# A change to a kernel

A Trainium2 kernel in raw Bass. Each change is traced through the code before it is run; then its result is given, and at the end why.

## The inputs

From the reference program:

~~~python
kernel_name = 'mk_flamingo_gated_d2_seqx_r4_36c070'
~~~

The reference program's inputs, by name, type and shape:

~~~text
x: float32 [8, 256, 512]
ctx_2048: float32 [8, 256, 512]
g_xattn: float32 [2]
g_ffn: float32 [2]
L0_ffn_w_gate_up: float32 [4096, 512]
L0_ffn_w_proj: float32 [512, 2048]
L1_xattn_q_w: float32 [512, 512]
L1_xattn_q_b: float32 [512]
L1_xattn_k_w: float32 [512, 512]
L1_xattn_k_b: float32 [512]
L1_xattn_v_w: float32 [512, 512]
L1_xattn_v_b: float32 [512]
L1_xattn_k_img_w: float32 [512, 512]
L1_xattn_k_img_b: float32 [512]
L1_xattn_v_img_w: float32 [512, 512]
L1_xattn_v_img_b: float32 [512]
L1_xattn_o_w: float32 [512, 512]
L1_xattn_o_b: float32 [512]
L1_xattn_norm_q_w: float32 [512]
L1_xattn_norm_k_w: float32 [512]
L1_xattn_norm_k_img_w: float32 [512]
L1_ffn_w_norm: float32 [512]
L1_ffn_w_gv: float32 [4096, 512]
L1_ffn_w_out: float32 [512, 2048]
~~~

## The kernel

This version passes the check below. Parts that the changes do not touch are left out, as marked.

~~~python
from collections import namedtuple
from contextlib import ExitStack
import concourse.bass as bass
from concourse import mybir
ALU = mybir.AluOpType
ACT = mybir.ActivationFunctionType
F32 = mybir.dt.float32
BF16 = mybir.dt.bfloat16
F16 = mybir.dt.float16
U16T = mybir.dt.uint16
AX_X = mybir.AxisListType.X
P = 128
D = 512
KD = D // P
HID = 2048
KH = HID // P
NB = 8
S = 256
TB = S // P
NT = NB * TB
NH = 16
DH = D // NH
HH = NH // 2
NG = NH // 4
HV = DH + 1
TRI = S + P
SCALE = float(DH) ** -0.5
W_COLS = KD * 2 * HID + KH * D
UP_AT = KD * 2 * HID
W_STEP = W_COLS // NB
UNIT = W_STEP // 3
LN_EPS = 1e-5
MAGIC = 1.5 * 2.0 ** 23
NEG = -1e30
Sems = namedtuple("Sems", """
    ld_cst ld_gc ld_x0 ld_x1 ld_kt0 ld_kt1 ld_rv0 ld_rv1 ld_w00 ld_w01 ld_w02 ld_w1a ld_w1b ld_wk ld_wk2 ld_wv ld_sel ld_wqo ld_kb ld_row ld_wn
# ... lines 37 to 43 stand in the diff
    c_pv c_pvr c_pjq c_qss c_qinv c_qn c_qt c_qtr c_po c_xo c_const c_vb c_vo c_vor c_bias c_xb
    d_st d_line d_hw d_xr d_tq d_q d_sv d_qt d_g d_gu d_sg d_u d_so d_tu d_u16 d_ut d_last d_lasta d_lastv d_y d_res
""".split())
# ... lines 47 to 49 left out
    def up(self):
        self.n += 1
        return self.sem, 1
    def now(self):
        return self.sem, self.n
class Ring:
    def __init__(self, banks, order):
        self.banks, self.order = banks, order
        assert len(order) % len(banks) == 0
        self.index = {o[0]: k for k, o in enumerate(order) if o}
    def bank(self, name):
        return self.banks[self.index[name] % len(self.banks)]
    def freed(self, name, turn):
        k = self.index[name]
        while True:
            k -= len(self.banks)
            if k < 0:
                k += len(self.order)
                turn -= 1
            if self.order[k]:
                _, sem, n, j, late = self.order[k]
                if turn - late in range(NB):
                    return sem, n * (turn - late) + j + 1
                if turn < -1:
                    return sem, 0
class Places:
    def __init__(self, raised):
        self.raised, self.at, self.last = raised, {}, {}
    def put(self, bank, name, batch):
        sem, n, j, _ = self.raised[name]
        self.at[name, batch] = (bank,) + self.last[bank]
        self.last[bank] = (sem, n * batch + j + 1)
    def turn(self, turn, orders):
        for bank, names in zip((4, 5, 6, 7), orders):
            for name in names.split():
                batch = turn - self.raised[name][3]
                if batch in range(NB) and (name, batch) not in self.at:
                    self.put(bank, name, batch)
# ... lines 88 to 105 left out
def as16(bank, dt):
    return bank.bitcast(dt)
def doubled(v):
    return bass.AP(tensor=v.tensor, offset=v.offset, ap=[v.ap[0], (0, 2), v.ap[1]])
def corners(bank):
    return bank[:, 0:2 * S].rearrange("p (a b) -> p a b", a=2)[:, :, 0:P]
def strip(bank, m):
    return corners(bank)[:, :, m * DH:(m + 1) * DH]
def build(nc, x, ctx, ctxT, gates, w0, w1, wkv, wqo, vec, wnorm, wqk, cols, cst, masks, selq, selc, out):
    with ExitStack() as stack:
        def sb(name, shape, dt):
            return stack.enter_context(nc.sbuf_tensor(name, shape, dt))
        X = sb("X", [P, NT * D], F32)
        W0 = sb("W0", [P, W_COLS], BF16)
        W1 = sb("W1", [P, W_COLS], BF16)
        ARENA = sb("ARENA", [P, 20416], F32)
        KEEP = [("identf", (P,), F32), ("identb", (P,), BF16), ("ones", (DH,), F32), ("gate", (4,), F32), ("tgate", (4,), F32),
                ("minus_half", (4,), F32), ("abs_sum", (24,), F32), ("scl", (24,), F32), ("wscale", (4,), F32), ("mv", (2, 2), F32),
                ("stats", (2, 6), F32), ("ve", (2,), F32), ("rstd", (2,), F32), ("mean", (2,), F32), ("ss", (3, 8), F32),
                ("sm", (3, 4), F32), ("selc", (4, P), BF16), ("trip", (P,), BF16), ("row", (D,), F32), ("qbias", (D,), BF16), ("cols", (12,), F32),
                ("nqk", (4,), F32), ("mvd", (2, 2), F32), ("statsd", (2, 6), F32), ("rstdd", (2,), F32), ("ri", (2,), F32), ("slope", (2,), F32),
                ("shift", (2,), F32), ("smd", (4, 2), F32), ("sv", (2, 2), F32), ("warm", (2,), F32), ("wmax", (16,), F32), ("hs", (4,), F32), ("yv", (2,), F32), ("yi", (2,), F32), ("um", (2, 4), F32), ("so", (2, 2), F32)]
        keep, kept = views(ARENA, KEEP)
# ... lines 129 to 133 left out
        bufA = area(rest, [("wkv", (2, KD * D), F32), ("xn", (TB, D), F32), ("QT", (2 * KD, S), F32), ("KT", (2 * KD, S), F32),
                           ("RV", (2 * TB, D), F32), ("PT", (8, TRI), F32), ("OT", (KD, S), F32), ("tmp", (TB, D), F32), ("kv", (2, D), F32),
                           ("block", (P,), BF16), ("maskS", (4, P), BF16), ("maskT", (4, P), BF16), ("selq", (2, P), BF16), ("count", (2, DH), F32),
                           ("NM", (TB, NH), F32), ("MHL", (2 * TB, P), BF16), ("MTA", (2, S), BF16), ("rec", (TB, NH), F32)])
        w1f = W1[:, :].bitcast(F32)
        scrA = area(w1f, [("raw0", (3, UNIT), F32), ("raw1", (2, UNIT), F32), ("a", (4, UNIT), BF16), ("sg", (4, UNIT), BF16),
                          ("s", (3, UNIT), BF16), ("t", (UNIT,), BF16), ("m", (UNIT,), BF16),
                          ("SS", (2, S), F32)])
        pre = area(W0[:, :].bitcast(F32), [("cst", (2 * P,), F32), ("masks", (8 * P,), F32), ("selq", (2 * P,), F32), ("selc", (4 * P,), F32)])
        below, CT = rest[:, 0:rest.free_size() - KD * S], rest[:, rest.free_size() - KD * S:].rearrange("p (k s) -> p k s", k=KD)
        bufB = area(below, [("wqo", (2, KD * D), F32), ("xn", (TB, D), F32), ("XT", (4, KD * S), F16), ("SG", (2, D), F32), ("h", (3, D), F32),
# ... lines 145 to 147 left out
        w0f = W0[:, :].bitcast(F32)
        bufW = area(w0f, [("K", (TB, D), F32), ("KT", (2 * KD, S), F32), ("QT", (2 * KD, S), F32), ("V", (TB, D), F32),
                          ("u", (TB, HID), F32), ("planes", (2 * KD, S), U16T), ("wqk", (D,), F32)])
        bufW.update({n + "16": v for n, v in area(w0f, [("K", (TB, 2 * D), U16T), ("KT", (2 * KD, 2 * S), U16T), ("QT", (2 * KD, 2 * S), U16T)]).items()})
# ... lines 152 to 154 left out
        bufC = area(below, [("wqo", (2, KD * D), F32), ("F", (TB, D), F32), ("xn", (TB, D), F32), ("PT", (8, 2 * S), F32), ("OT", (KD, S), F32),
                            ("UT", (KH * P,), BF16), ("U16", (HID,), BF16), ("q16", (TB, D), BF16), ("QQ", (TB, D), BF16), ("SG", (2, D), F32),
                            ("h", (TB, D), F32), ("K0", (TB, D), F32), ("sq", (D,), BF16), ("NM", (TB, NH), F32)])
        bufC.update(area(bufC["K0"].rearrange("p a b -> p (a b)"), [("wn", (D,), F32), ("rec", (S,), F32), ("MT", (S,), BF16),
                                                                          ("MHL", (TB, P), BF16)]))
        bufC.update({n + "16": v for n, v in area(below, [("wqo", (2, KD * D), F32), ("F", (TB, 2 * D), U16T), ("xn", (TB, 2 * D), U16T)]).items()})
        CT16 = CT.rearrange("p k s -> p (k s)").bitcast(U16T).rearrange("p (k s) -> p k s", k=KD)
# ... lines 162 to 167 stand in the diff
        by_bank = (2, 3, 0, 1)
        def scores_of(first):
            return [(f"sc{g}", s.a_scr, 4, g, late) for g in (first, first + 1)]
# ... lines 171 to 187 stand in the diff
        for j in range(8):
            raised[f"g{j}"], raised[f"v{j}"] = (s.d_sg, 8, j, 3), (s.d_u, 8, j, 3)
        for g in range(NG):
# ... lines 191 to 215 left out
        for turn in range(3, NB):
# ... lines 217 to 255 left out
        def half(n):
# ... lines 257 to 259 left out
        def sync_program(sp):
# ... lines 261 to 275 left out
            def load_w0(n):
                if n < 3 * NB:
                    sp.wait_ge(s.a_sg, max(0, n - 2))
                    sp.dma_start(scrA["raw0"][:, n % 3, :], w0[:, n * UNIT:(n + 1) * UNIT]
                                 ).then_inc((s.ld_w00, s.ld_w01, s.ld_w02)[n % 3], 16)
            def load_w1(n):
                if n < 3 * NB:
                    sp.wait_ge(s.a_abs, max(0, n - 1))
                    sp.dma_start(scrA["raw1"][:, n % 2, :], w1[:, n * UNIT:(n + 1) * UNIT]).then_inc((s.ld_w1a, s.ld_w1b)[n % 2], 16)
            def store_kv(b, i):
                n = 4 * b + i
                if i < TB:
                    sp.wait_ge(s.a_kb, TB * b + i + 1)
                else:
                    sp.wait_ge(s.a_kvr, n + 1)
                sp.dma_start(kv_store[b, i // 2, i % 2, :, :], staged(b, i)).then_inc((s.st_kv0, s.st_kv1)[n % 2], 16)
            load_keys(0)
            sp.dma_start(bufA["wkv"][:, 0, 0:2 * D], wkv[:, 0:2 * D]).then_inc(s.ld_wk, 16)
            sp.dma_start(keep["row"], vec[:, 0:D]).then_inc(s.ld_kb, 16)
            sp.dma_start(bufA["wkv"][:, 0, 2 * D:KD * D], wkv[:, 2 * D:KD * D]).then_inc(s.ld_wk2, 16)
# ... lines 296 to 300 left out
            sp.dma_start(bufA["wkv"][:, 1, :], wkv[:, KD * D:2 * KD * D]).then_inc(s.ld_wv, 16)
# ... lines 302 to 343 left out
            sp.wait_ge(s.a_kv, 4 * NB)
            sp.dma_start(bufB["wqo"].rearrange("p a b -> p (a b)"), wqo).then_inc(s.ld_wqo, 16)
            sp.wait_ge(s.a_ot, 3 * NB)
            sp.wait_ge(s.a_abs, 3 * NB)
# ... lines 348 to 350 left out
            for n in range(3 * NB):
# ... lines 352 to 359 left out
                sp.dma_start(bufB["raw"][:, n % 2, :], w1[:, n * UNIT:(n + 1) * UNIT]).then_inc((s.ld_w1a, s.ld_w1b)[n % 2], 16)
# ... lines 361 to 364 left out
            def turn_planes(src, done):
                sp.dma_start_transpose(bufW["planes"].rearrange("p a b -> p (a b)").rearrange("p (n s) -> p n s", s=P),
                                       src.rearrange("p a b -> p (a b)")).then_inc(done, 16)
# ... lines 368 to 401 left out
            def store_halves(d, t):
                sp.wait_ge(s.st_out1, 16 * d)
                for n in range(2):
                    sp.wait_ge(s.d_res, TB * d + t + n + 1)
                    sp.dma_start(out[d * TB + t, :, half(n)], xt_of(d, t)[:, half(n)]).then_inc(s.st_out1, 16)
# ... lines 407 to 453 left out
        def tensor_program(pe):
# ... lines 455 to 458 left out
            def part(v, j):
                return v[j * DH:(j + 1) * DH]
            def a_mask(to, mask):
                for m in range(4):
                    for j in range(4):
                        one = part(keep["identb"], j)[:, j * DH:(j + 1) * DH]
                        pe.matmul(strip(to[j], m), part(mask, j)[:, m, :], doubled(one), start=(m == 0), stop=False, skip_group_check=True)
            def a_scores(b, g):
                QT, KT = (bufA[n][:, b % 2 * KD + g, :] for n in ("QT", "KT"))
                pe.wait_ge(s.a_xtr, 2 * b + 2)
                pe.wait_ge((s.ld_kt0, s.ld_kt1)[b % 2], 16 * (b // 2 + 1))
                if (b, g) == (0, 0):
# ... lines 471 to 476 stand in the diff
                for t in range(TB):
                    for j in range(4):
                        mm = pe.matmul(banks[j][:, t * P:t * P + (t + 1) * P], part(QT, j)[:, t * P:(t + 1) * P], part(KT, j)[:, 0:(t + 1) * P],
                                       start=False, stop=(t == 1), skip_group_check=True)
                mm.then_inc(s.a_sc, 1)
            def a_max_turn(turn, b, half):
                pe.wait_ge(*ringA[0].freed(f"mt{half}", turn))
                pe.wait_ge(s.a_mhl, 2 * b + half + 1)
                bank = as16(banks[0], BF16)
                for t in range(TB):
                    mm = pe.transpose(bank[:, t * P:(t + 1) * P], bufA["MHL"][:, 2 * half + t, :], keep["identb"])
                mm.then_inc(s.a_mt, 1)
            def a_probs(b, g):
                QT, KT = (bufA[n][:, b % 2 * KD + g, :] for n in ("QT", "KT"))
                SEL, MT = bufA["selq"][:, g % 2, :], bufA["MTA"][:, g // 2, :]
                pe.wait_ge(s.a_mtr, 2 * b + g // 2 + 1)
                if (b, g) == (0, 0):
# ... lines 494 to 499 stand in the diff
                a_mask(banks[4:8], bufA["maskT"])
                for kb in range(TB):
                    at, q0 = kb * S, kb * P
                    for j in range(4):
                        pe.matmul(banks[4 + j][:, at:at + S - q0], part(KT, j)[:, q0:q0 + P], part(QT, j)[:, q0:S], start=False, stop=False,
                                  skip_group_check=True)
                for kb in range(TB):
                    at, q0 = kb * S, kb * P
                    for j in by_bank:
                        mm = pe.matmul(banks[4 + j][:, at:at + S - q0], part(SEL, j), part(MT, j)[:, q0:S], start=False, stop=True,
                                       skip_group_check=True)
                        if kb == 1:
                            mm.then_inc(s.a_st, 1)
            def a_weigh(turn, b, half):
                RV = bufA["RV"][:, b % 2 * TB:(b % 2 + 1) * TB, :]
                pv = banks[4]
                pe.wait_ge(*ringA[4].freed(f"pv{half}", turn))
                pe.wait_ge((s.ld_rv0, s.ld_rv1)[b % 2], 16 * (b // 2 + 1))
                pe.wait_ge(s.a_ex, 16 * b + 8 * half + 8)
                for n in range(2):
                    for kb in range(TB):
                        at, q0 = kb * S, kb * P
                        for j in range(4):
                            c = (2 * half + n) * P + j * DH
                            mm = pe.matmul(part(pv, j)[:, n * S + q0:(n + 1) * S], RV[:, kb, c:c + DH], bufA["PT"][:, 4 * n + j, at:at + S - q0],
                                           start=(kb == 0), stop=(kb == 1), skip_group_check=True)
                mm.then_inc(s.a_pv, 1)
            def a_sum(turn, b, half):
                total = banks[5]
                pe.wait_ge(s.a_ex, 16 * b + 8 * half + 8)
                pe.wait_ge(*ringA[5].freed(f"sum{half}", turn))
                for n in range(2):
                    for kb in range(TB):
                        at, q0 = kb * S, kb * P
                        for j in range(4):
                            mm = pe.matmul(part(total, j)[:, q0:S], bufA["count"][:, n, :], bufA["PT"][:, 4 * n + j, at:at + S - q0],
                                           start=(kb == 0 and n == 0), stop=(kb == 1 and n == 1), skip_group_check=True)
                mm.then_inc(s.a_sum, 1)
            def a_turn_sums(turn, b):
                if b < NB - 1:
                    pe.wait_ge(*ringA[1].freed("ot2", turn))
                pe.wait_ge(s.a_sumr, 2 * b + 2)
                turned(banks[1 if b < NB - 1 else 5], [scrA["SS"][:, half, t * P:(t + 1) * P] for half in range(2) for t in range(TB)],
                       keep["identf"]).then_inc(s.a_ot, 1)
            def a_turn_out(turn, b):
                pe.wait_ge(s.a_pvr, 2 * b + 2)
                for t in range(TB):
                    pe.wait_ge(*ringA[6 + t].freed(f"ot{t}", turn))
                    turned(banks[6 + t], [bufA["OT"][:, g, t * P:(t + 1) * P] for g in range(NG)], keep["identf"]).then_inc(s.a_ot, 1)
            def a_turn_x(turn, f):
                for t in range(TB):
                    pe.wait_ge(*ringA[6 + t].freed(f"xt{t}", turn))
                    pe.wait_ge(s.a_xn, 2 * f + t + 1)
                    turned(banks[6 + t], [bufA["xn"][:, t, k * P:(k + 1) * P] for k in range(KD)], keep["identf"]).then_inc(s.a_xt, 1)
            def a_project(turn, b, i, ks=range(KD)):
                what, t = i // TB, i % TB
                at = bank_of_kv(b, i)
                bank = banks[at]
# ... lines 558 to 563 stand in the diff
                    if not what and k == 2:
                        pe.wait_ge(s.ld_wk2, 16)
# ... lines 566 to 582 stand in the diff
                q, first = 8 * b + p, 2 * ((p + 1) % 2)
                if p == 0:
                    pe.wait_ge(*((s.b_x, 16 * b) if b else (s.b_xl, 2)))
                if q == 0:
                    pe.wait_ge(s.a_r, 16)
                    pe.wait_ge(s.a_scr, 4 * NB)
# ... lines 589 to 592 left out
                for part_ in parts:
                    bank, col, done = banks[first + part_], part_ * HID + 2 * p * P, (s.b_g, s.b_gu)[part_]
                    for i in sides:
                        for k in range(KD):
                            at = k * 2 * HID + col + i * P
                            pe.matmul(bank[:, i * S:(i + 1) * S], W0[:, at:at + P], xt_half(b, 0)[:, k, :], start=(k == 0), stop=False)
                            mm = pe.matmul(bank[:, i * S:(i + 1) * S], W0[:, at:at + P], xt_half(b, 1)[:, k, :], start=False, stop=(k == KD - 1))
                    if i:
                        mm.then_inc(done, 1)
            def m_weights():
                pe.wait_ge(s.m_in, 1)
                pe.wait_ge(s.a_abs, 3 * NB)
                pe.wait_ge(s.a_mtr, 2 * NB)
                for j in range(4):
                    pe.matmul(part(banks[0], j)[:, 0:P], keep["ones"], diag, start=True, stop=True, skip_group_check=True)
                for j in range(4):
                    mm = pe.matmul(part(banks[0], j)[:, P:P + 24], keep["ones"], keep["abs_sum"], start=True, stop=True, skip_group_check=True)
                mm.then_inc(s.m_tot, 1)
            pe.wait_ge(s.const, 1)
            for n in range(10):
                pe.matmul(banks[7], bufA["MHL"][:, 0, :], bufA["MHL"].rearrange("p a b -> p (a b)"), start=True, stop=True)
            a_project(0, 0, 0)
# ... lines 615 to 621 stand in the diff
                if not end:
                    a_project(turn, b, 2)
                a_scores(b, 0)
# ... lines 625 to 630 stand in the diff
                if not end:
                    a_project(turn, b, 3, (2, 3))
                if not front:
# ... lines 634 to 647 stand in the diff
                    a_project(turn, b, 3)
                a_probs(b, 1)
                a_scores(b, 2)
                if end:
                    a_turn_out(turn, e)
                a_weigh(turn, b, 0)
# ... lines 654 to 666 stand in the diff
                    a_project(turn, f, 1)
                else:
                    m_weights()
                    b_gate_up(0, 0, (1,), (0,))
                a_probs(b, 3)
            def b_project(b, p):
                q = 8 * b + p
                if b == 0:
                    pe.wait_ge(s.a_r, 2 * NB + p + 1)
                pe.wait_ge(s.b_hl, q + 1)
                for t in range(TB):
                    if p == 0:
                        pe.wait_ge(*((s.b_xy, 2 * b - 1 + t) if b else (s.a_otr, 3 * NB - 1 + t)))
                    for i in range(2):
                        m = 2 * p + i
                        for what in range(2):
                            mm = pe.matmul(banks[6 + t], hx(q, what)[:, i * S + t * P:i * S + (t + 1) * P], W0[:, UP_AT + m * D:UP_AT + (m + 1) * D],
# ... lines 684 to 693 left out
            def c_product(name, f, src, t, w, ks=range(KD)):
                to, sem, value = bank_c(name, f)
                pe.wait_ge(sem, value)
                for k in ks:
                    mm = pe.matmul(to, src[:, k, t * P:(t + 1) * P], WQ[w][:, k, :], start=(k == 0), stop=(w == "o" and k == KD - 1))
                if w == "q" and ks[-1] == KD - 1:
                    pe.wait_ge(s.c_bias, 1)
                    mm = pe.matmul(to, keep["trip"], keep["qbias"], start=False, stop=True)
# ... lines 702 to 721 left out
            def c_turn(name, f, src, made, n, done):
                for k in range(2):
# ... lines 724 to 726 left out
                    turned(to, [src[:, t, c * P:(c + 1) * P] for c in (2 * k, 2 * k + 1) for t in range(TB)], keep["identf"]).then_inc(done, 1)
# ... lines 728 to 731 left out
            def c_turn_x(f):
                src = bufC["xn"] if f else bufC["F"]
                for t in range(TB):
# ... lines 735 to 737 left out
                    turned(to, [src[:, t, k * P:(k + 1) * P] for k in range(KD)], keep["identf"]).then_inc(s.c_xt, 1)
            def c_scores(b, g):
                QT, KT = (bufW[n][:, b % 2 * KD + g, :] for n in ("QT", "KT"))
# ... lines 741 to 758 left out
            def c_probs(b, g):
                QT, KT = (bufW[n][:, b % 2 * KD + g, :] for n in ("QT", "KT"))
# ... lines 761 to 971 left out
        def scalar_program(act):
            def copy(to, src):
                return act.activation(to, src, ACT.Copy)
            act.wait_ge(s.ld_gc, 32)
            act.activation(keep["tgate"], keep["gate"], ACT.Tanh).then_inc(s.gate, 1)
            def a_signs(b, u):
                n = 3 * b + u
                raw = scrA["raw0"][:, n % 3, :]
                act.wait_ge((s.ld_w00, s.ld_w01, s.ld_w02)[n % 3], 16 * (n // 3 + 1))
                act.wait_ge(s.a_r, max(0, n - 3))
# ... lines 982 to 992 stand in the diff
                    act.wait_ge((s.st_kv0, s.st_kv1)[n % 2], 16 * (n // 2))
                act.wait_ge(s.a_kv, n + 1)
                copy(staged(b, i), banks[bank_of_kv(b, i)]).then_inc(s.a_kvr, 1)
            def a_probs(b, g):
                for k, j in enumerate(by_bank):
# ... lines 998 to 1000 left out
                    act.activation(bufA["PT"][:, h % 8, :], banks[4 + j][:, 0:TRI], ACT.Exp, scale=SCALE).then_inc(s.a_ex, 1)
            def a_weighed(b, half):
                act.wait_ge(s.a_ot, 3 * b)
                act.wait_ge(s.a_pv, 2 * b + half + 1)
                copy(bufA["OT"][:, 2 * half:2 * half + 2, :], banks[4].rearrange("p (a b) -> p a b", a=2)).then_inc(s.a_pvr, 1)
# ... lines 1006 to 1011 stand in the diff
                act.wait_ge(s.a_xt, 2 * f + t + 1)
                copy(bufA["QT"][:, f % 2 * KD:(f % 2 + 1) * KD, t * P:(t + 1) * P], banks[6 + t].rearrange("p (a b) -> p a b", a=KD)
                     ).then_inc(s.a_xtr, 1)
            def a_abs_sum(b, u):
                n = 3 * b + u
                raw = scrA["raw1"][:, n % 2, :]
                act.wait_ge((s.ld_w1a, s.ld_w1b)[n % 2], 16 * (n // 2 + 1))
                act.activation(raw, raw, ACT.Abs, accum_out=keep["abs_sum"][:, n:n + 1]).then_inc(s.a_abs, 1)
# ... lines 1020 to 1030 left out
            a_signs(0, 0)
            a_queries(0, 0)
            a_queries(0, 1)
# ... lines 1034 to 1077 stand in the diff
                    a_projected(f, 1)
                a_probs(b, 3)
                if not end:
# ... lines 1081 to 1163 left out
            def c_turn_q(f):
# ... lines 1165 to 1168 left out
                for c in range(KD):
                    act.wait_ge(s.c_qt, 2 * f + c // 2 + 1)
                    act.activation(bufW["QT"][:, f % 2 * KD + c, :], bank_c(f"tq{c // 2}", f)[0][:, c % 2 * S:(c % 2 + 1) * S], ACT.Copy,
                                   scale=keep["nqk"][:, c:c + 1]).then_inc(s.c_qtr, 1)
            def c_probs(b, g):
                for j in (0, 2):
# ... lines 1175 to 1177 left out
                    act.activation(bufC["PT"][:, h % 8:h % 8 + 2, :], bank[:, j:j + 2, :], ACT.Exp, scale=SCALE).then_inc(s.c_ex, 1)
# ... lines 1179 to 1186 left out
            def d_gate(d, j):
# ... lines 1188 to 1191 left out
                act.activation(bufC["SG"][:, n % 2, :], bank_c(f"g{j}", d)[0], ACT.Silu, scale=keep["sv"][:, d % 2, t:t + 1]).then_inc(s.d_sg, 1)
            def d_round_u(d, t, n):
                half = bufW["u"][:, t, n * 1024:(n + 1) * 1024]
                act.wait_ge(s.d_so, 2 * d + t + 1)
                act.activation(half, half, ACT.Copy, bias=MAGIC, scale=keep["ss"][:, t, 5:6]).then_inc(s.d_tu, 1)
# ... lines 1197 to 1332 left out
        def vector_program(v):
# ... lines 1334 to 1342 left out
            for n in range(3):
                v.memset(keep["trip"][DH * n:DH * n + 1, :], 1.0)
            def stats(f, made, d=""):
# ... lines 1346 to 1353 left out
                v.tensor_scalar(keep["ve" + d], keep["mv" + d][:, :, 1], LN_EPS, None, ALU.add).then_inc(made, 1)
            def normed(f, t, xn, d=""):
                return v.tensor_scalar(xn[:, t, :], xt_of(f, t), keep["mv" + d][:, t, 0:1], keep["rstd" + d][:, t:t + 1],
                                       ALU.subtract, ALU.mult)
            def a_scores(b, g):
                NM = bufA["NM"][:, :, 8 * (g // 2):8 * (g // 2) + 8].rearrange("p t (j n) -> p t j n", n=2)
                v.wait_ge(s.a_sc, 4 * b + g + 1)
                for t in range(TB):
                    got = v.tensor_reduce(NM[:, t, :, g % 2], bank[:, 0:4, t * P:t * P + (t + 1) * P], AX_X, ALU.max, negate=True)
                got.then_inc(s.a_scr, 1)
            def a_max_parts(b, half):
                nm = bufA["NM"][:, :, 8 * half:8 * half + 8].rearrange("p t (j n) -> p t j n", n=2)
                hi, lo = (bufA["MHL"][:, 2 * half:2 * half + 2, :].rearrange("p t (j c) -> p t j c", c=DH)[:, :, :, 2 * n:2 * n + 2]
                          for n in range(2))
                v.wait_ge(s.a_scr, 4 * b + 2 * half + 2)
                v.wait_ge(s.a_mt, max(0, 2 * (b - 1) + half + 1))
# ... lines 1370 to 1372 left out
            def a_max_rows(b, half):
                v.wait_ge(s.a_st, max(0, 16 * (b - 1) + 8 * half + 8))
                v.wait_ge(s.a_mt, 2 * b + half + 1)
                v.tensor_copy(bufA["MTA"][:, half, :], as16(banks[0], BF16)[:, 0:S]).then_inc(s.a_mtr, 1)
            def a_reciprocals(b):
                v.wait_ge(s.a_ot, 3 * b + 1)
                for t in range(TB):
                    sums = banks[5 if b == NB - 1 else 1].rearrange("p (a t j c) -> p a t j c", a=2, t=TB, c=DH)[:, :, t, :, 0:2]
                    got = v.reciprocal(bufA["rec"][:, t, :].rearrange("p (a n j) -> p a n j", a=2, n=2), sums.rearrange("p a j n -> p a n j"))
                got.then_inc(s.a_otr, 1)
            def a_divide(b):
# ... lines 1384 to 1387 left out
                for t in range(TB):
                    r = bufA["rec"][:, t, :]
                    r = bass.AP(tensor=r.tensor, offset=r.offset, ap=[r.ap[0], r.ap[1], (0, DH)])
                    v.wait_ge(s.a_ot, 3 * b + t + 2)
                    v.wait_ge(s.a_xo, max(0, 2 * (b - 1) + t + 1))
                    v.tensor_tensor(bufA["tmp"][:, t, :].rearrange("p (h c) -> p h c", c=DH),
                                    banks[6 + t].rearrange("p (h c) -> p h c", c=DH), r, ALU.mult).then_inc(s.a_otr, 1)
            def a_add_out(b):
                v.wait_ge(s.a_otr, 3 * b + 3)
                for t in range(TB):
                    v.scalar_tensor_tensor(out=xt_of(b, t), in0=bufA["tmp"][:, t, :], scalar=keep["tgate"][:, 0:1], in1=xt_of(b, t),
                                           op0=ALU.mult, op1=ALU.add).then_inc(s.a_xo, 1)
            def a_distance(b, u):
# ... lines 1401 to 1410 stand in the diff
                v.tensor_tensor(t, size, t, ALU.add).then_inc(*own.up())
            def a_ternary(b, u):
                n = 3 * b + u
                sign, t, m = scrA["sg"][:, n % 4, :], scrA["t"], scrA["m"]
                v.wait_ge(*own.now())
                v.tensor_tensor(t, t, m, ALU.mult).then_inc(*own.up())
# ... lines 1417 to 1426 stand in the diff
                v.wait_ge(*own.now())
                v.tensor_tensor(left, row, hi, ALU.subtract).then_inc(*own.up())
                v.wait_ge(*own.now())
                v.tensor_copy(part, left).then_inc(*own.up())
                v.wait_ge(*own.now())
                v.tensor_tensor(left, left, part, ALU.subtract).then_inc(*own.up())
                v.tensor_copy(hi[DH:2 * DH, :], part[DH:2 * DH, :]).then_inc(*own.up())
                v.wait_ge(*own.now())
                v.tensor_copy(hi[2 * DH:3 * DH, :], left[2 * DH:3 * DH, :]).then_inc(s.c_bias, 1)
            def b_turn_first():
                for t in range(TB):
                    part = slice(t * P, (t + 1) * P)
                    v.wait_ge(s.b_xh, t + 1)
                    v.tensor_tensor(xt_half(0, 1)[:, :, part], banks[6 + t].rearrange("p (k s) -> p k s", k=KD), xt_half(0, 0)[:, :, part],
# ... lines 1441 to 1446 left out
            def m_largest():
                v.wait_ge(*own.now())
                v.tensor_reduce(hs[:, 2:3], keep["wmax"], AX_X, ALU.max).then_inc(*own.up())
# ... lines 1450 to 1453 left out
            for turn in range(NB + 1):
                f, b, e, last = turn, turn - 1, turn - 2, turn - 3
                front, back, end = f < NB, b >= 0, e >= 0
                late = turn in (1, NB)
                if back:
                    a_scores(b, 0)
                    if not front:
                        v.wait_ge(s.a_xt, 2 * NB)
                        v.wait_ge(s.b_rstd, 1)
# ... lines 1463 to 1466 left out
                    if not late:
# ... lines 1468 to 1470 left out
                    if not front:
                        b_turn_first()
                    if late:
# ... lines 1474 to 1476 left out
                if front:
                    v.wait_ge((s.ld_x0, s.ld_x1)[f % 2], 16 * (f // 2 + 1))
                    stats(f, s.a_ve)
                if turn == 0:
# ... lines 1481 to 1483 left out
                    v.tensor_copy(bufA["block"], pre["cst"][:, P:2 * P]).then_inc(s.const, 1)
                if back and not late:
                    a_max_rows(b, 0)
                if front:
                    v.wait_ge(s.a_xt, 2 * f)
                    v.wait_ge(s.a_rstd, f + 1)
                    for t in range(TB):
                        normed(f, t, bufA["xn"]).then_inc(s.a_xn, 1)
                if turn == 0:
# ... lines 1493 to 1499 left out
                    v.tensor_copy(bufA["selq"].rearrange("p a b -> p (a b)"), pre["selq"]).then_inc(s.const, 1)
# ... lines 1501 to 1529 left out
            v.tensor_reduce(hs[:, 2:3], banks[0][:, 0:P], AX_X, ALU.max).then_inc(*own.up())
# ... lines 1531 to 1554 left out
            v.reciprocal(sc[:, 2:4], keep["ve"]).then_inc(s.m_scl, 1)
# ... lines 1556 to 1573 left out
            def b_fold(b):
                acc = bufB["acc"][:, b % 2, :]
                v.wait_ge(s.b_acc, 7 * (b + 1))
                v.tensor_tensor(acc[:, 0:S], acc[:, 0:S], acc[:, S:2 * S], ALU.add).then_inc(s.b_fold, 1)
            def b_mean(b):
                sums = bank_c("bs", b)[0][:, 0:4].rearrange("p (t n) -> p t n", n=2)[:, :, 0]
                v.wait_ge(s.b_ss, b + 1)
                v.tensor_scalar(keep["yv"], sums, 1.0 / HID, hs[:, 1:2], ALU.mult, ALU.add).then_inc(s.b_me, 1)
# ... lines 1582 to 1586 left out
            def b_ternary(b, u):
# ... lines 1588 to 1594 left out
                v.tensor_tensor(W1[:, at:at + UNIT], bufB["pos"], bufB["neg"], ALU.subtract).then_inc(s.b_w1, 1)
# ... lines 1596 to 1610 left out
            def c_max_rows(b):
                v.wait_ge(s.c_st, 16 * b)
                v.wait_ge(s.c_mt, b + 1)
                v.tensor_copy(bufC["MT"], as16(bank_c("mt", b)[0], BF16)[:, 0:S]).then_inc(s.c_mtr, 1)
# ... lines 1615 to 1630 left out
            def c_weigh(b, g):
# ... lines 1632 to 1635 left out
                v.reciprocal(bufC["rec"], to[:, S:2 * S]).then_inc(*own.up())
                v.wait_ge(*own.now())
                v.tensor_tensor(bufC["OT"][:, g, :], to[:, 0:S], bufC["rec"], ALU.mult).then_inc(s.c_pvr, 1)
# ... lines 1639 to 1704 left out
            def d_largest(d, j):
                t, n = j // 4, j % 4
                apart = (d, t) == (NB - 1, 1) and n > 1
                if n % 2 or apart:
                    first, m = (n, n - 1) if apart else (n - 1, n // 2)
                    v.wait_ge(s.d_u, 8 * d + j + 1)
                    v.tensor_reduce(keep["um"][:, t, m:m + 1], bufW["u"][:, t, first * D:(n + 1) * D], AX_X, ALU.max, apply_absolute_value=True).then_inc(*own.up())
            def d_scale_u(d, t):
# ... lines 1713 to 1715 left out
                v.tensor_reduce(am, keep["um"][:, t, 0:parts], AX_X, ALU.max).then_inc(*own.up())
# ... lines 1717 to 1728 left out
            def d_half_integers(d, t):
                first = bufW["u"][:, t, 0:1024]
                v.wait_ge(s.d_so, 2 * d + t + 1)
                v.tensor_scalar(first, first, ss[:, t, 5:6], MAGIC, ALU.mult, ALU.add).then_inc(*own.up())
# ... lines 1733 to 1763 left out
            def bias_rows(b):
# ... lines 1765 to 1773 left out
                if b == 3:
# ... lines 1775 to 1778 left out
                    v.wait_ge(s.a_kb, TB * NB)
                    v.tensor_scalar(keep["row"], bufB["row"], keep["tgate"][:, 1:2], None, ALU.mult).then_inc(s.c_bias, 1)
            for b in range(NB):
                f, last = b + 1, b == NB - 1
                for p in range(8):
# ... lines 1784 to 1803 left out
                    if p == 2 and not last:
                        v.wait_ge(s.b_xt, 2)
                        v.wait_ge(s.b_rstd, f + 1)
# ... lines 1807 to 1987 left out
        def pool_program(pool):
            def inverse_root(to, src, n):
                return pool.tensor_tensor(to, src, keep["minus_half"][:, 0:n], ALU.pow)
            pool.wait_ge(s.const, 1)
            def a_add_bias(b, t):
                kv = staged(b, t)
# ... lines 1994 to 2004 stand in the diff
                pool.wait_ge(*own.now())
                pool.tensor_scalar(keep["yi"], keep["yi"], keep["tgate"][:, 2:3], None, ALU.mult).then_inc(s.b_inv, 1)
            def c_rstd(f):
                pool.wait_ge(s.c_ve, f + 1)
                inverse_root(keep["rstd"], keep["ve"], TB).then_inc(s.c_rstd, 1)
# ... lines 2010 to 2014 left out
            def root_of_mean(to, total, n):
                pool.tensor_scalar(to, total, 1.0 / D, 1e-6, ALU.mult, ALU.add).then_inc(*own.up())
                pool.wait_ge(*own.now())
                return inverse_root(to, to, n)
            def d_line(c):
                mean, var = keep["mvd"][:, :, 0], keep["mvd"][:, :, 1]
# ... lines 2021 to 2026 left out
                inverse_root(r, r, TB).then_inc(*own.up())
# ... lines 2028 to 2032 left out
                pool.tensor_tensor(shift, mean, slope, ALU.mult).then_inc(*own.up())
# ... lines 2034 to 2038 left out
                inverse_root(ri, ri, TB).then_inc(*own.up())
# ... lines 2040 to 2045 left out
            def c_queries_root(f, t):
                pool.wait_ge(s.c_qss, 2 * f + t + 1)
                pool.wait_ge(s.c_qn, max(0, 2 * (f - 1) + t + 1))
                root_of_mean(keep["sm"][:, 2, t:t + 1], keep["ss"][:, 2, t:t + 1], 1).then_inc(s.c_qinv, 1)
            own = Own(s.pool_own)
            for b in range(NB):
                if b == 0:
                    pool.wait_ge(s.b_ve, 1)
                    inverse_root(keep["rstd"], keep["ve"], TB).then_inc(s.b_rstd, 1)
                else:
                    b_inverse(b - 1)
                if b + 1 < NB:
                    pool.wait_ge(s.b_ve, b + 2)
                    inverse_root(keep["rstd"], keep["ve"], TB).then_inc(s.b_rstd, 1)
            c_rstd(0)
            c_keys_root(0)
# ... lines 2062 to 2084 left out
        with nc.Block() as block:
            block.sync(sync_program)
            block.gpsimd(pool_program)
            block.scalar(scalar_program)
            block.tensor(tensor_program)
            block.vector(vector_program)
def arrays_of(inputs):
# ... lines 2092 to 2097 left out
    block = (r[:, None] // 64 == r[None, :] // 64).astype(np.float32)
    mask_s = np.where(r[None, :] > r[:, None], NEG, 0.0).astype(np.float32)
    strips = [np.tile(m.T.reshape(4, DH, P).transpose(1, 0, 2), (4, 1, 1)).reshape(P, 4 * P) for m in (mask_s, mask_s.T)]
    selq = np.zeros((P, 2, P), np.float32)
    for j in range(4):
        for g in range(2):
            selq[DH * j + g, g] = selq[DH * j + 2 + g, g] = 1.0
    selc = np.zeros((P, NG, P), np.float32)
    for j in range(4):
        for g in range(NG):
            selc[DH * j + g, g] = selc[DH * j + NG + g, g] = 1.0
# ... lines 2109 to 2141 left out
~~~

## The check

Each version is built for the chip and then run in the instruction-level simulator with its race detector on. The run must end, and the outputs must be finite and agree with the reference within bounds. A version can fail by a data race, a semaphore race, a deadlock, NaN or inf, wrong values, a read of memory that it has not written, or a refusal by the build. The simulator fills memory that was never written with NaN and refuses most reads of bytes that still belong to an earlier tile. The race detector takes semaphore waits and drains, with what follows from them, as order. Queue order serves between TensorE's matmuls and transposes, except in the row-tile case below; on another engine it does not order a compute instruction's write after an earlier compute instruction's read, whatever the distance. It also counts as data races, when nothing orders them, two engines on one PSUM bank and 32-partition quadrant, reads included; two matmuls from different row tiles of one tiling mode into one bank and quadrant; and two Pool instructions in which different Q7 cores both read or both write the same 16 partitions, the cores being counted from each operand's start partition. A wait on an engine's compute instruction covers its earlier compute instructions. Most reads of SBUF or PSUM bytes last written under another tensor's name are refused, padding included.

## Change 1, to the kernel above

~~~diff
--- before.py
+++ after.py
@@ -37,7 +37,7 @@
 ld_k0 ld_k1 ld_v0 ld_v1 st_kv0 st_kv1 st_out0 st_out1
     own pool_own const gate m_in m_tot m_scl
     a_ve a_rstd a_xn a_xt a_xtr a_sc a_scr a_mhl a_mt a_mtr a_st a_ex a_pv a_pvr a_sum a_sumr a_ot a_otr a_xo
-    a_kb a_ab a_sg a_gs a_s a_r a_abs a_kv a_kvr
+    a_kb a_ab a_sg a_gs a_s a_cl st_s0 st_s1 ld_s0 ld_s1 ld_s2 a_r a_abs a_kv a_kvr
     b_ve b_rstd b_xn b_xt b_xh b_xl b_x b_g b_gu b_sg b_h b_sq b_acc b_fold b_ss b_me b_inv b_hh b_hl b_pr b_xy b_neg b_w1
     c_ve c_rstd c_xn c_xt c_xtr c_kss c_kinv c_kn c_kt c_ktr c_sc c_scr c_mhl c_mt c_mtr c_st c_ex
     c_ks c_kd c_qs c_qd c_xs c_xd c_row ld_nq
@@ -162,6 +162,7 @@
         diag = scrA["raw0"][:, 0, 0:P]
         bank = stack.enter_context(nc.psum_tensor("bank", [P, 8, 512], F32))
         banks = [bank[:, n, :] for n in range(8)]
+        sum_store = nc.dram_tensor("sum_store", (3, P, UNIT // 4), BF16, kind="Internal").ap()
         kv_store = nc.dram_tensor("kv_store", (NB, 2, TB, P, D), F32, kind="Internal").ap()
         s = Sems(*[stack.enter_context(nc.semaphore("s_" + name)) for name in Sems._fields])
         late = 1
@@ -171,17 +172,19 @@
         def probs_of(j, first):
             return [(f"pr{g}", s.a_ex, 16, 4 * g + by_bank.index(j), late) for g in (first, first + 1)]
         kv = [[(f"kv{i}", s.a_kvr, 4, i, late * (i // 2))] for i in range(4)]
-        gs = [("gs0", s.a_s, 3, 0, 0), ("gs1", s.a_s, 3, 1, late), ("gs2", s.a_s, 3, 2, late)]
         ringA = [Ring([banks[0]], scores_of(0) + [("mt0", s.a_mtr, 2, 0, late)] + scores_of(2) + [("mt1", s.a_mtr, 2, 1, late)]),
                  Ring([banks[1]], scores_of(0) + [("ot2", s.a_otr, 3, 0, 2)] + kv[0] + scores_of(2) + kv[1]),
-                 Ring([banks[2]], scores_of(0) + gs[1:3] + scores_of(2) + gs[0:1]),
-                 Ring([banks[3]], scores_of(0) + gs[1:3] + scores_of(2) + gs[0:1]),
+                 Ring([banks[2]], scores_of(0) + scores_of(2)),
+                 Ring([banks[3]], scores_of(0) + scores_of(2)),
                  Ring([banks[4]], [("pv1", s.a_pvr, 2, 1, 2)] + probs_of(0, 0) + [("pv0", s.a_pvr, 2, 0, late)] + probs_of(0, 2)),
                  Ring([banks[5]], [("sum1", s.a_sumr, 2, 1, 2)] + probs_of(1, 0) + [("sum0", s.a_sumr, 2, 0, late)] + probs_of(1, 2)),
                  Ring([banks[6]], kv[2] + probs_of(2, 0) + [("ot0", s.a_otr, 3, 1, 2), ("xt0", s.a_xtr, 2, 0, 0)] + probs_of(2, 2)),
                  Ring([banks[7]], kv[3] + probs_of(3, 0) + [("ot1", s.a_otr, 3, 2, 2), ("xt1", s.a_xtr, 2, 1, 0)] + probs_of(3, 2))]
         def staged(b, i):
             return bufA["tmp"][:, i, :] if 4 * b + i < TB else bufA["kv"][:, i % 2, :]
+        sums = keep["qbias"].rearrange("p (a n) -> p a n", a=2)
+        def sums_of(n):
+            return banks[2 if n in (0, 2) else 7 if n > 1 and n % 3 == 1 else 5][:, S:2 * S]
         def bank_of_kv(b, i):
             return {(0, 1): 5, (NB - 1, 3): 1}.get((b, i), (1, 1, 6, 7)[i])
         raised = {"mt": (s.c_mtr, 1, 0, 1)}
@@ -471,6 +474,8 @@
                     pe.wait_ge(s.const, 3)
                 if (b, g) == (NB - 1, 2):
                     pe.wait_ge(s.a_kvr, 4 * NB)
+                if b == 0 and g in (0, 2):
+                    pe.wait_ge(s.a_s, g + 1)
                 for j in range(4):
                     pe.wait_ge(*(ringA[j].freed(f"sc{g}", b + 1) if (b, g, j) != (0, 0, 1) else (s.a_kvr, 1)))
                 a_mask(banks[0:4], bufA["maskS"])
@@ -494,6 +499,8 @@
                     pe.wait_ge(s.a_kvr, 2)
                 if (b, g) == (NB - 1, 0):
                     pe.wait_ge(s.b_xl, 2)
+                if g % 2 == 0:
+                    pe.wait_ge(s.a_s, min(3 * b + (4 if g else 3 if b else 2), 3 * NB))
                 for j in range(4):
                     if (b, g, j) != (NB - 1, 0, 3):
                         pe.wait_ge(*ringA[4 + j].freed(f"pr{g}", b + 1))
@@ -558,6 +565,8 @@
                 W = bufA["wkv"][:, what, :].rearrange("p (k d) -> p k d", k=KD)
                 pe.wait_ge((s.ld_wk, s.ld_wv)[what], 16)
                 pe.wait_ge((s.ld_kt0, s.ld_kt1)[b % 2], 16 * (b // 2 + 1))
+                if i == 3 and 0 < b < NB - 1:
+                    pe.wait_ge(s.a_s, 3 * b + 2)
                 if at != 5 and ks[0] == 0:
                     pe.wait_ge(*ringA[at].freed("kv0" if (b, i) == (NB - 1, 3) else f"kv{i}", turn))
                 for k in ks:
@@ -566,17 +575,21 @@
                     mm = pe.matmul(bank, bufA["KT"][:, b % 2 * KD + k, t * P:(t + 1) * P], W[:, k, :], start=(k == 0), stop=(k == KD - 1))
                 if ks[-1] == KD - 1:
                     mm.then_inc(s.a_kv, 1)
-            def a_group_sum(turn, b, u):
-                n, first = 3 * b + u, 2
+            def a_group_sum(b, u):
+                n = 3 * b + u
                 pe.wait_ge(s.a_ab, n + 1)
-                for half in range(2):
-                    pe.wait_ge(*ringA[first + half].freed(f"gs{u}", turn))
-                    mm = pe.matmul(banks[first + half], bufA["block"], scrA["a"][:, n % 4, half * D:(half + 1) * D], start=True, stop=True)
+                if n == 1:
+                    pe.wait_ge(s.a_kvr, 2)
+                if n == 2:
+                    pe.wait_ge(s.a_scr, 2)
+                for c in range(4):
+                    mm = pe.matmul(part(sums_of(n), c), bufA["block"][:, P // 2 - DH // 2:P // 2 + DH // 2],
+                                   scrA["a"][:, n % 4, c * S:(c + 1) * S], start=True, stop=True, skip_group_check=True)
                 mm.then_inc(s.a_gs, 1)
             def b_turn_first():
                 for t in range(TB):
                     to = banks[6 + t]
-                    pe.wait_ge(*((s.a_ex, 16 * (NB - 2) + 14) if t else (s.a_kvr, 4 * NB - 1)))
+                    pe.wait_ge(*((s.a_s, 3 * NB - 1) if t else (s.a_kvr, 4 * NB - 1)))
                     pe.wait_ge(s.b_xn, t + 1)
                     turned(to, [bufB["xn"][:, t, k * P:(k + 1) * P] for k in range(KD)], keep["identf"]).then_inc(s.b_xt, 1)
             def b_gate_up(b, p, parts=(0, 1), sides=(0, 1)):
@@ -615,7 +628,7 @@
             a_project(0, 0, 1)
             pe.wait_ge(s.const, 2)
             a_turn_x(0, 0)
-            a_group_sum(0, 0, 0)
+            a_group_sum(0, 0)
             for turn in range(1, NB + 1):
                 f, b, e = turn, turn - 1, turn - 2
                 front, end = f < NB, e >= 0
@@ -625,6 +638,7 @@
                 if end:
                     a_project(turn, b, 2)
                     a_weigh(turn, e, 1)
+                    a_group_sum(b, 1)
                 else:
                     a_project(turn, b, 3, (0, 1))
                 a_scores(b, 1)
@@ -634,14 +648,17 @@
                     b_turn_first()
                 if end:
                     a_sum(turn, e, 1)
+                    a_group_sum(b, 2)
+                else:
+                    a_group_sum(b, 1)
                 if end and front:
                     a_project(turn, b, 3)
-                a_group_sum(turn, b, 1)
                 a_max_turn(turn, b, 0)
                 if end:
                     a_turn_sums(turn, e)
                 a_probs(b, 0)
-                a_group_sum(turn, b, 2)
+                if not end:
+                    a_group_sum(b, 2)
                 if front:
                     a_project(turn, f, 0)
                 else:
@@ -654,13 +671,12 @@
                 a_scores(b, 3)
                 a_sum(turn, b, 0)
                 if front:
+                    a_group_sum(f, 0)
                     a_turn_x(turn, f)
                 else:
                     b_gate_up(0, 0, (0,), (0,))
                 a_max_turn(turn, b, 1)
-                if front:
-                    a_group_sum(turn, f, 0)
-                else:
+                if not front:
                     b_gate_up(0, 0, (0,), (1,))
                 a_probs(b, 2)
                 if front:
@@ -982,11 +998,24 @@
                 act.activation(scrA["a"][:, n % 4, :], raw, ACT.Abs).then_inc(s.a_ab, 1)
                 act.activation(scrA["sg"][:, n % 4, :], raw, ACT.Sign).then_inc(s.a_sg, 1)
             def a_group_mean(b, u):
-                n, first = 3 * b + u, 2
+                n = 3 * b + u
                 act.wait_ge(s.a_r, max(0, n - 2))
                 act.wait_ge(s.a_gs, n + 1)
-                act.activation(scrA["s"][:, n % 3, :].rearrange("p (a b) -> p a b", a=2), bank[:, first:first + 2, :], ACT.Copy,
-                               scale=1.0 / 64).then_inc(s.a_s, 1)
+                act.wait_ge((s.st_s0, s.st_s1)[n % 2], 16 * (n // 2))
+                act.wait_ge(s.a_r, max(0, n - 1))
+                act.activation(sums[:, n % 2, :], sums_of(n), ACT.Copy, scale=1.0 / 64).then_inc(s.a_s, 1)
+            def a_put_sums(b, u):
+                n = 3 * b + u
+                act.wait_ge(s.a_cl, n + 1)
+                act.dma_start(sum_store[n % 3, :, :], sums[:, n % 2, :]).then_inc((s.st_s0, s.st_s1)[n % 2], 16)
+            def a_spread_sums(b, u):
+                n = 3 * b + u
+                act.wait_ge((s.st_s0, s.st_s1)[n % 2], 16 * (n // 2 + 1))
+                for g in range(2):
+                    src = sum_store[n % 3, g * DH // 2, :]
+                    src = bass.AP(tensor=src.tensor, offset=src.offset, ap=[(0, 64), (DH * S, 4), (1, S)])
+                    act.dma_start(scrA["s"][g * 64:(g + 1) * 64, n % 3, :].rearrange("p (c n) -> p c n", c=4), src
+                                  ).then_inc((s.ld_s0, s.ld_s1, s.ld_s2)[n % 3], 16)
             def a_projected(b, i):
                 n = 4 * b + i
                 if n >= 2 * TB:
@@ -1006,6 +1035,8 @@
             def a_summed(b, half):
                 act.wait_ge(s.a_ot, 3 * b)
                 act.wait_ge(s.a_sum, 2 * b + half + 1)
+                if b < NB - 1:
+                    act.wait_ge(s.a_gs, 3 * b + (6 if half else 4))
                 copy(scrA["SS"][:, half, :], banks[5][:, 0:S]).then_inc(s.a_sumr, 1)
             def a_queries(f, t):
                 act.wait_ge(s.a_st, max(0, 16 * (f - 1)))
@@ -1034,44 +1065,64 @@
             a_projected(0, 1)
             a_group_mean(0, 0)
             a_signs(0, 1)
+            a_put_sums(0, 0)
             for turn in range(1, NB + 1):
                 f, b, e = turn, turn - 1, turn - 2
                 front, end = f < NB, e >= 0
                 a_signs(b, 2)
+                if not end:
+                    a_spread_sums(b, 0)
                 if end:
                     a_abs_sum(b, 0)
                 a_projected(b, 2)
                 if end:
                     a_weighed(e, 1)
+                    a_group_mean(b, 1)
                     if not front:
                         b_turn_first()
                     a_summed(e, 1)
+                    a_put_sums(b, 1)
+                    a_group_mean(b, 2)
                 if front and end:
                     a_signs(f, 0)
+                if end:
+                    a_spread_sums(b, 1)
+                    a_put_sums(b, 2)
                 if front:
                     a_projected(b, 3)
-                a_group_mean(b, 1)
+                if not end:
+                    a_group_mean(b, 1)
                 a_probs(b, 0)
                 if not end:
+                    a_put_sums(b, 1)
                     a_signs(f, 0)
-                a_group_mean(b, 2)
+                    a_spread_sums(b, 1)
+                    a_group_mean(b, 2)
                 if end:
+                    a_spread_sums(b, 2)
                     a_abs_sum(b, 1)
                 if front:
                     a_projected(f, 0)
                 else:
                     a_projected(b, 3)
+                if not end:
+                    a_put_sums(b, 2)
                 a_probs(b, 1)
                 a_abs_sum(b, 2 if end else 0)
+                if not end:
+                    a_spread_sums(b, 2)
                 a_weighed(b, 0)
                 if front:
                     a_signs(f, 1)
                 a_summed(b, 0)
                 if front:
+                    a_group_mean(f, 0)
                     a_queries(f, 0)
                     a_queries(f, 1)
-                    a_group_mean(f, 0)
+                    a_put_sums(f, 0)
                 a_probs(b, 2)
+                if front:
+                    a_spread_sums(f, 0)
                 if not end:
                     a_abs_sum(b, 1)
                 if front:
@@ -1401,10 +1452,10 @@
                 n = 3 * b + u
                 size, mean = scrA["a"][:, n % 4, :], scrA["s"][:, n % 3, :]
                 t, m = scrA["t"], scrA["m"]
-                v.wait_ge(s.a_s, n + 1)
+                v.wait_ge((s.ld_s0, s.ld_s1, s.ld_s2)[n % 3], 32 * (n // 3 + 1))
+                if n < 16:
+                    v.tensor_reduce(keep["wmax"][:, n:n + 1], sums[:, n % 2, :], AX_X, ALU.max).then_inc(*own.up())
                 v.wait_ge(s.a_r, n)
-                v.tensor_scalar(mean, mean, 1e-8, None, ALU.max).then_inc(*own.up())
-                v.wait_ge(*own.now())
                 v.tensor_tensor(t, mean, size, ALU.subtract).then_inc(*own.up())
                 v.wait_ge(*own.now())
                 v.tensor_tensor(m, size, t, ALU.is_gt).then_inc(*own.up())
@@ -1417,10 +1468,6 @@
                 v.wait_ge(*own.now())
                 v.wait_ge(s.a_sg, n + 1)
                 v.tensor_tensor(W0[:, n * UNIT:(n + 1) * UNIT], t, sign, ALU.mult).then_inc(s.a_r, 1)
-                if n < 16:
-                    v.wait_ge(s.a_r, n + 1)
-                    v.tensor_reduce(keep["wmax"][:, n:n + 1], W0[:, n * UNIT:(n + 1) * UNIT], AX_X, ALU.max, apply_absolute_value=True
-                                    ).then_inc(*own.up())
             def split_row(row, left, part):
                 hi = keep["qbias"]
                 v.tensor_copy(hi, row).then_inc(*own.up())
@@ -1994,11 +2041,26 @@
                 pool.wait_ge(s.ld_kb, 16)
                 pool.wait_ge(s.a_kvr, 4 * b + t + 1)
                 pool.tensor_tensor(kv, kv, keep["row"], ALU.add).then_inc(s.a_kb, 1)
-            for f in range(NB):
-                pool.wait_ge(s.a_ve, f + 1)
-                inverse_root(keep["rstd"], keep["ve"], TB).then_inc(s.a_rstd, 1)
-                a_add_bias(f, 0)
-                a_add_bias(f, 1)
+            def a_least(b, u):
+                n = 3 * b + u
+                mean = sums[:, n % 2, :]
+                pool.wait_ge(s.a_s, n + 1)
+                pool.tensor_scalar(mean, mean, 1e-8, None, ALU.max).then_inc(s.a_cl, 1)
+            for turn in range(NB + 1):
+                f, b = turn, turn - 1
+                if f < NB:
+                    pool.wait_ge(s.a_ve, f + 1)
+                    inverse_root(keep["rstd"], keep["ve"], TB).then_inc(s.a_rstd, 1)
+                if b >= 0:
+                    a_least(b, 1)
+                    a_least(b, 2)
+                if f < NB:
+                    a_add_bias(f, 0)
+                    if b >= 0:
+                        a_least(f, 0)
+                    a_add_bias(f, 1)
+                    if b < 0:
+                        a_least(f, 0)
             def b_inverse(b):
                 pool.wait_ge(s.b_me, b + 1)
                 inverse_root(keep["yi"], keep["yv"], TB).then_inc(*own.up())
~~~

### Trace

**1. The hunks in order.**
- Sems: adds `a_cl`, `st_s0/1`, `ld_s0/1/2`.
- Setup: DRAM `sum_store`; the `gs` entries leave rings 2 and 3; `sums` is laid over `qbias`; `sums_of(n)` picks bank 2, 7 or 5, columns S:2S.
- PE `a_scores`, `a_probs`, `a_project`: new `a_s` waits.
- PE `a_group_sum`: four column-tile matmuls; `b_turn_first` t=1 now waits on `a_s`.
- PE turn loop: group sums move.
- ACT: `a_group_mean` writes `sums`; new `a_put_sums`, `a_spread_sums`; `a_summed` waits `a_gs`; loop reordered.
- DVE: `a_distance` waits `ld_s*`; the clamp goes; `wmax` is taken from `sums`.
- Pool: new `a_least`; the loop runs to `NB + 1`.

**2. Shapes and operands.** W_COLS = 16384 + 8192 = 24576, W_STEP = 3072, UNIT = 1024, S = 256. `block[:, 48:80]` is K=128, M=32: 16 columns of group 0 and 16 of group 1. Output partition 32c+i holds chunk c. The spread reads row `g * DH // 2` = 0 or 16, with a step of 32 rows over 4 chunks, broadcast to 64 partitions. The destination is [64, 4, 256] with partitions in dim 0. K is the full 128, so no row tiles differ. `sums` is [P, 2, 256] BF16, exactly `qbias`. Pool clamps in SBUF, which it may touch. All of this is legal.

**3. Is `sums` reused safely?** `a_group_mean` for n waits `st_s` at 16*(n//2), so store n-2 has read the slot, and `a_r` ≥ n-1, so ternary n-2 has finished and with it the earlier `wmax` read on that queue. For n=2: st_s0 ≥ 16, a_r ≥ 1. For n=23: st_s1 ≥ 176, a_r ≥ 22. `sum_store[n%3]` and `s[n%3]` were last read for n-3, which a_r ≥ n-1 also covers. Two spread DMAs share one semaphore, but the wait is for the full 32, so partial counts do no harm.

**4. Bank 5.** Does ACT read it while PE writes? In turn 2, PE runs `a_sum(2, 0, 1)` into columns 0:256, then n=5 into 256:512. `a_summed(0, 1)` waits `a_gs` ≥ 6, so both writes have ended. `a_probs(1, 0)` then waits a_s ≥ 6. Later n=6 follows `a_sum(b, 0)` with b=1; `a_summed(1, 0)` waits a_gs ≥ 7 and `a_probs(1, 2)` waits a_s ≥ 7. `start=True` clears only bits, and the sum group has already stopped, so its data stay. The order holds.

**5. Banks 7 and 2.** n=4 goes to bank 7 after `a_weigh(2, 0, 1)`, which waits a_ex ≥ 16, so the last probabilities there were read. `a_project(1, 3)` then waits a_s ≥ 5. n=0 and n=2 use bank 2: n=2 waits a_scr ≥ 2, and scores (0,0) and (0,2) wait a_s ≥ 1 and ≥ 3. Nothing collides here.

**6. Waits across ACT and Pool, first turns.** `a_put_sums(0, 0)` needs a_cl ≥ 1; Pool reaches `a_least(0, 0)` after a_kvr ≥ 2, which ACT supplied earlier. In turn 1 `a_put_sums(0, 1)` needs a_cl ≥ 2; Pool first needs a_ve ≥ 2 from `stats(1)`. In turn 2 `a_put_sums(1, 1)` needs a_cl ≥ 5, behind a_ve ≥ 3. The vector lines between `a_scores(b, 0)` and `stats` are left out, so only the printed part can be called acyclic. Where a_distance and a_ternary stand on that queue is also unprinted.

**7. Last turn, turn = 8: f=8, b=7, e=6.** Pool has no `f < NB` work, but runs `a_least(7, 1)` and `a_least(7, 2)`. The second waits `pool.wait_ge(s.a_s, n + 1)` with n=23, so a_s ≥ 24. Only after this loop comes `pool.wait_ge(s.b_ve, 1)` and the `inverse_root(...)` with `then_inc(s.b_rstd, 1)`. Before the change the Pool loop ended at `a_add_bias(7, 1)`, so b_rstd did not stand behind any group mean of turn 8.

Who needs b_rstd in turn 8? The vector program: `if not front: v.wait_ge(s.a_xt, 2 * NB)`, `v.wait_ge(s.b_rstd, 1)`. The lines directly after it are left out; the wait sits where the normalisation for part B needs `rstd`, which yields `b_xn`.

Who needs b_xn? PE in turn 8: `if not front: b_turn_first()`, whose body waits `pe.wait_ge(s.b_xn, t + 1)`. In PE order this precedes `if end: a_sum(turn, e, 1); a_group_sum(b, 2)`.

So group sum n=23 is behind b_xn.

**8. Closing the loop.** a_s = 24 comes from ACT `a_group_mean(7, 2)`, which waits `a_gs` ≥ 24. a_gs reaches 24 only with PE `a_group_sum(7, 2)`. That is queued behind PE `b_turn_first`, which waits b_xn. b_xn is behind DVE's wait for b_rstd ≥ 1. b_rstd's first increment is behind Pool's `a_least(7, 2)`, waiting for a_s ≥ 24. Every member waits on the next.

Could another instruction raise b_rstd? The printed increments are Pool's alone, and the later wait `v.wait_ge(s.b_rstd, f + 1)` counts one per batch, which those already supply: b=0 gives 1 and 2. Could b_xn be raised before the vector wait? The normalised rows need `keep["rstd"]` for that statistic, and the wait exists for them; the producing line itself is unprinted.

ACT adds a second arc: its `b_turn_first()` also stands between `a_group_mean(7, 1)` and `a_group_mean(7, 2)`.

**9. Remaining places.** `wmax` from `sums`: t = size + (mean - size) is near mean, so the maximum differs only by BF16 rounding. `split_row` writes `qbias` on DVE after the ternaries, and their ld_s waits follow the stores. `b_turn_first` t=1 waits a_s ≥ 23, which covers n=22 in bank 7; n=22 itself does not depend on b_rstd. These do not outrank step 8.

**10. Weighing.** The banks and buffers examined are ordered. The Pool queue puts the final clamp before the first `b_rstd`, while the group sum that the clamp needs is queued on PE behind work needing that `b_rstd`. This holds on every schedule, since each queue issues in order. The forecast is a hang in turn 8, before any output is written.

Verdict before the run: it deadlocks (chance of passing: 4 in 100).

### Result

The version deadlocked.

~~~text
DeadlockException: Deadlock detected!
simulate(): machine quiescent with 29 timeline(s) still parked — deadlock:
  core 0 I-13588: parked on SemWait { wait: SyncWait { sync_type: semaphore, id: 171, ant_name: Some("s_b_rstd"), wait_mode: sem_ge_imm, wait_value: Some(1), wait_reg: None }, receive_overhead_ns: 7 }
  core 0 I-2063: parked on SemWait { wait: SyncWait { sync_type: semaphore, id: 173, ant_name: Some("s_b_xt"), wait_mode: sem_ge_imm, wait_value: Some(1), wait_reg: None }, receive_overhead_ns: 8 }
  core 0 I-269: parked on SemWait { wait: SyncWait { sync_type: semaphore, id: 169, ant_name: Some("s_a_kvr"), wait_mode: sem_ge_imm, wait_value: Some(32), wait_reg: None }, receive_overhead_ns: 0 }
  core 0 I-6750: parked on SemWait { wait: SyncWait { sync_type: semaphore, id: 172, ant_name: Some("s_b_xn"), wait_mode: sem_ge_imm, wait_value: Some(1), wait_reg: None }, receive_overhead_ns: 29 }
[cut]
~~~

## Trying a fix

Steps 7 and 8: `s_b_rstd` at 1, `s_b_xn` at 1 and ACT's `s_b_xt` at 1 are their ring; Pool's own line is likely in the cut part. The first `b_rstd` must leave Pool before `a_least(7, 2)`; opening turn 8 keeps it clear of both clamps.

~~~diff
--- before.py
+++ after.py
@@ -2052,4 +2052,7 @@
                     pool.wait_ge(s.a_ve, f + 1)
                     inverse_root(keep["rstd"], keep["ve"], TB).then_inc(s.a_rstd, 1)
+                else:
+                    pool.wait_ge(s.b_ve, 1)
+                    inverse_root(keep["rstd"], keep["ve"], TB).then_inc(s.b_rstd, 1)
                 if b >= 0:
                     a_least(b, 1)
@@ -2112,8 +2115,5 @@
             own = Own(s.pool_own)
             for b in range(NB):
-                if b == 0:
-                    pool.wait_ge(s.b_ve, 1)
-                    inverse_root(keep["rstd"], keep["ve"], TB).then_inc(s.b_rstd, 1)
-                else:
+                if b:
                     b_inverse(b - 1)
                 if b + 1 < NB:
~~~

Pool now waits only for `b_ve` before the first `b_rstd`, so DVE, PE and ACT can reach group sum 23, and `a_least(7, 2)` then gets its `a_s` of 24. The count of `b_rstd` is unchanged, and the write of `rstd` keeps its `b_ve` wait. The remaining risk is a second ring in turn 8, where the unprinted places of `a_distance` and `a_ternary` on DVE matter, or a race that the hang hid. A pass is likelier than not. Chance of passing: 77 in 100.

The patched version passed the check.

The run confirms that the circle is gone and that the check finds no second fault behind it; the patched version was not run on a chip. The patch cures the fault and keeps the whole change, but now `a_least(7, 1)` also waits behind `b_ve`. "must leave Pool before" is too strong: moving `a_group_sum(b, 2)` and ACT's `a_group_mean(b, 2)` ahead of their `b_turn_first()` may also break the ring, with `a_sum(turn, e, 1)` moved too, since it writes the bank that the mean reads. That is untried, and whether the mean's `a_r` wait of 22 would then be met rests on left-out vector lines. "waits only for `b_ve`" holds for turn 8 alone: the waits of turn 7, those of `a_least(7, 0)` and `a_add_bias(7, 1)` among them, still stand earlier on that queue. "ACT's `s_b_xt`" rests on a left-out body.

## Why change 1 failed

The deciding rule is in-order issue: instructions behind an unmet wait on their queue do not run. It comes from the engines having one instruction stream each. In the passing kernel the Pool loop ended with its bias adds and held no clamp, so no wait on that queue named `a_s` before part B's first root. A chip would hang too, since its engines also synchronise only through semaphores.

The trace in hindsight. Steps 7 and 8 decided it, and the run agrees with both. The parked `s_b_xt` wait fits the second arc through ACT that step 8 named. Step 7 rested on left-out lines for what raises `b_xn` after the vector wait; the parked waits agree with that reading. Step 6 left open the vector order in earlier turns; the patched version, which differs only on Pool, settles that it does not hang in the simulator.

To carry over. When work that waits on another engine is added to an in-order queue, list the increments queued behind it and check whether the awaited increment needs any of them first, directly or through other queues, above all in the last trip, where the next phase's prologue is interleaved.
